# A change to a kernel

A Trainium2 kernel in raw Bass. Each change is traced through the code before it is run; then its result is given, and at the end why.

## The inputs

From the reference program:

~~~python
kernel_name = 'mk_gnn_preln_d2_gnn_r8_20d13c'
~~~

The reference program's inputs, by name, type and shape:

~~~text
x: float32 [1250, 512]
src: int32 [20000]
dst: int32 [20000]
L0_gnn_norm1_g: float32 [512]
L0_gnn_norm1_b: float32 [512]
L0_gnn_norm2_g: float32 [512]
L0_gnn_norm2_b: float32 [512]
L0_gnn_W_conv: float32 [512, 512]
L0_gnn_b_conv: float32 [512]
L0_gnn_Wq: float32 [512, 512]
L0_gnn_Wk: float32 [512, 512]
L0_gnn_Wv: float32 [512, 512]
L0_gnn_Wo: float32 [512, 512]
L0_gnn_proj: float32 [256, 64]
L1_gnn_eps: float32 []
L1_gnn_W1: float32 [512, 1024]
L1_gnn_b1: float32 [1024]
L1_gnn_g1: float32 [1024]
L1_gnn_be1: float32 [1024]
L1_gnn_W2: float32 [1024, 512]
L1_gnn_b2: float32 [512]
L1_gnn_g2: float32 [512]
L1_gnn_be2: float32 [512]
~~~

## The kernel

This version passes the check below. Parts that the changes do not touch are left out, as marked.

~~~python
from contextlib import ExitStack
import concourse.bass as bass
from concourse import mybir
F32 = mybir.dt.float32
F32R = mybir.dt.float32r
F16 = mybir.dt.float16
F8 = mybir.dt.float8e4
I32 = mybir.dt.int32
U8 = mybir.dt.uint8
ALU = mybir.AluOpType
ACT = mybir.ActivationFunctionType
AX = mybir.AxisListType
P = 128
KIB = 1024
N, D, HID, E = 1250, 512, 1024, 20000
# ... lines 16 to 18 left out
T = 10
L = N // T
FB = D // P
# ... lines 22 to 43 left out
Y_OF = [next(j for j, (a, b) in enumerate(Y_TILES) if a <= i < b) for i in range(T)]
# ... lines 45 to 50 left out
NPAR = sum(n for _, n in PARAMS)
PAR0 = {}
for _n, _k in PARAMS:
    PAR0[_n] = sum(k for _, k in PARAMS[:len(PAR0)])
# ... lines 55 to 69 left out
LAST_COLS = {"A32": (850, 300), "A33": (1150, 100)}
END_COLS = [(0, 500), (500, 500), (1000, 250)]
def u_cols(f):
    return END_COLS if f == FB - 1 else COLS
def unit_cols(name):
# ... lines 75 to 81 stand in the diff
    "", "G1 G3 G5 G7 G9 A00 A20 A01 A21", "K0 N1 D1 TA0", "K1 F1 TA1", "PT Q1 WO0", "Q0 N0 WO1",
    "hT0 hT2 hT4 hT6 hT8 P MX0 MX1 MX2 MX3 KV0 KV1 KV2 KV3 O0 O1 O2 O3",
    "hT1 hT3 hT5 hT7 hT9 FR V0 V1 G0 G2 G4 G6 G8 D0 A10 D2 A30 A11"))
    for name in names.split()}
LAST_BANKS = (6, 4, 0, 1, 2, 3, 7, 5)
assert len(LAST_BANKS) == len(LAST)
def plan_banks():
    place, used = {}, [0] * 8
    def take(name, bank):
        place[name] = (bank, used[bank])
        used[bank] += 1
    for slot in SLOTS:
        for name in slot:
            if name in PAIR_BANKS:
                for bank in PAIR_BANKS[name]:
                    take(f"{name}.{bank % 2}", bank)
            elif name in LONE_BANKS:
                take(name, LONE_BANKS[name])
            if name == "K0":
                take("firsts", 7)
                take("chosen1", 5)
# ... lines 103 to 111 stand in the diff
            take(f"x{i}", 6)
        take(f"g{i}", 7)
    take("B20", 6)
    for n, (f, c) in enumerate(A1_REST[1:]):
        take(f"B{f}{c}", n)
    n = 5
    for b in range(HB):
        for c in range(NC):
            take(f"Z{b}{c}", n % 8)
            n += 1
    n = 0
    for f in range(FB):
        for c in range(NC):
            take(f"U{f}{c}", n % 6)
            n += 1
        for j in range(len(OUT_TILES) if f < FB - 1 else 0):
            take(f"out{f}{j}", 6 + (3 * f + j) % 2)
    for j, bank in enumerate(END_BANKS):
        take(f"out{FB - 1}{j}", bank)
# ... lines 131 to 140 left out
PLACE = plan_banks()
class Own:
    def __init__(self, eng, sem):
        self.eng, self.sem, self.n = eng, sem, 0
    def mark(self, ins):
        self.n += 1
        ins.then_inc(self.sem, 1)
        return self.n
    def after(self, n):
        self.eng.wait_ge(self.sem, n)
    def step(self, ins):
        self.after(self.mark(ins))
def gnn_kernel(nc, x, src, dst, params, eps, w_conv, wq, wk, wv, wo, proj, w1, w2, out):
    with ExitStack() as ctx:
        sems = {}
        def sem(name):
            if name not in sems:
                sems[name] = ctx.enter_context(nc.semaphore(name))
            return sems[name]
        def place(name, shape, dt, kib):
            pad = nc.sbuf_tensor(name + "_at", [P, int(kib * KIB)], U8)
            pad.__enter__()
            it = nc.sbuf_tensor(name, shape, dt)
            t = it.__enter__()
            it.__exit__(None, None, None)
            pad.__exit__(None, None, None)
            return t
# ... lines 168 to 174 left out
        ident = place("ident", [P, P], F32, 4.5)
# ... lines 176 to 184 left out
        sqr = place("sqr", [P, FB, D], F32, 100)
# ... lines 186 to 190 left out
        granule = place("granule", [P, GPR], F16, 6.6875)
        irregular = place("irregular", [1, 1], I32, 6.90625)
        neg_bc = place("neg_bc", [P, FB], F32, 6.9375)
        falls = place("falls", [L, 1], F16, 7)
# ... lines 195 to 201 stand in the diff
        mv_row = place("mv_row", [L, T, 2], F32, 86.90625)
        bn_tmp = place("bn_tmp", [P, 2, HB], F32, 87)
        bn_s = place("bn_s", [P, HB], F32, 87.09375)
        bn_t = place("bn_t", [P, HB], F32, 87.125)
        ln_tmp = place("ln_tmp", [L, 2, T], F32, 87.15625)
        var_eps = place("var_eps", [P, HB], F32, 7.65625)
        ln_s = place("ln_s", [L, T], F32, 87.25)
        ln_b = place("ln_b", [L, T], F32, 87.3125)
# ... lines 210 to 219 left out
        hh = place("hh", [L, T, D], F16, 45)
        hl = place("hl", [L, T, D], F16, 55)
        hT = place("hT", [P, FB, N], F32, 65)
        ring = place("ring", [P, 2, JOBS, CPL], F16, 112.75)
        S = place("S", [P, 2, JOBS, P], F16, 116.75)
# ... lines 225 to 228 left out
        edges_of = [place(f"edges_of{c}", [P, CHUNKS, w], F16, at) for c, ((_, w), at) in enumerate(zip(COLS, (125.75, 127.53125, 151)))]
# ... lines 230 to 248 left out
        def x_tile(i):
            return x_in[i // 2][:, i % 2, :]
# ... lines 251 to 270 left out
        x1 = place("x1", [L, T, D], F32, 154)
# ... lines 272 to 283 left out
        hring1 = place("hring1", [L, 3, D], F32, 146)
        first_rows = place("first_rows", [L, 2, D // 2], F32, 152)
# ... lines 286 to 290 left out
        banks = [ctx.enter_context(nc.psum_tensor(f"bank{i}", [P, 512], F32)) for i in range(8)]
        full = [sem(f"full{i}") for i in range(8)]
        free = [sem(f"free{i}") for i in range(8)]
        def open_group(eng, name):
            bank, turn = PLACE[name]
            if turn:
                eng.wait_ge(free[bank], turn)
            return banks[bank]
        def close_group(ins, name):
            ins.then_inc(full[PLACE[name][0]], 1)
        def read_group(eng, name):
            bank, turn = PLACE[name]
            eng.wait_ge(full[bank], turn + 1)
            return banks[bank]
        def free_group(ins, name):
            ins.then_inc(free[PLACE[name][0]], 1)
# ... lines 307 to 343 left out
        def _(sp):
            def key_weights(half):
                cols = slice(half * D // 2, (half + 1) * D // 2)
                sp.dma_start(wB[:, :, cols], w_t(wk)[:, :, cols]).then_inc(sem(f"d_wk{half}"), 16)
# ... lines 348 to 361 left out
            sp.dma_start(eps_col[:], eps.broadcast_to([P, 1])).then_inc(sem("d_par"), 16)
# ... lines 363 to 375 left out
            for half in range(2):
                sp.dma_start(w2_s[half][:], w_t(w2)[:, 4 * half:4 * half + 4, :]).then_inc(sem(f"d_w2{half}"), 16)
            sp.wait_ge(full[PLACE["WO1"][0]], PLACE["WO1"][1] + 1)
            sp.wait_ge(sem("s_w1l"), 2)
            for half in range(2):
                for r in ROWS:
                    sp.dma_start(x1[r, 5 * half:5 * half + 5, :], x_t[5 * half:5 * half + 5].rearrange("t l d -> l t d")[r])\
                      .then_inc(sem(f"d_x1{half}"), 16)
# ... lines 384 to 390 left out
        def _(pool):
# ... lines 392 to 418 left out
            def row_scales(i, n, done):
                s, b = ln_s[:, i:i + n], ln_b[:, i:i + n]
                own.step(pool.tensor_tensor(s, ln_tmp[:, 0, i:i + n], minus_half[0:L, 0:n], ALU.pow))
                pool.tensor_tensor(b, ln_tmp[:, 1, i:i + n], s, ALU.mult).then_inc(done, 1)
            def inverse_root(k, done):
                pool.tensor_tensor(bn_tmp[:, 1, k:k + 1], var_eps[:, k:k + 1], minus_half[:, 0:1], ALU.pow).then_inc(done, 1)
            def batch_scales(k, n, g, b, done):
                s, t = bn_s[:, k:k + n], bn_t[:, k:k + n]
                own.step(pool.tensor_tensor(bn_tmp[:, 1, k:k + n], var_eps[:, k:k + n], minus_half[:, 0:n], ALU.pow))
                own.step(pool.tensor_tensor(s, bn_tmp[:, 1, k:k + n], g, ALU.mult))
                own.step(pool.tensor_tensor(bn_tmp[:, 0, k:k + n], mv_f[:, k:k + n, 0], s, ALU.mult))
                pool.tensor_tensor(t, b, bn_tmp[:, 0, k:k + n], ALU.subtract).then_inc(done, 1)
# ... lines 431 to 434 left out
            own.step(pool.tensor_scalar(wcol[:, 1:2], wcol[:, 0:1], 1e-30, None, ALU.add))
# ... lines 436 to 439 left out
            factor = wscale[:, 0:1].broadcast_to([P, FB])
            pool.tensor_tensor(bn_0[:, 0, :], bn_s[:, 0:FB], factor, ALU.mult).then_inc(sem("s_bn0"), 1)
            pool.tensor_tensor(bn_0[:, 1, :], bn_t[:, 0:FB], factor, ALU.mult).then_inc(sem("s_bn0"), 1)
            def normed(i):
# ... lines 444 to 448 left out
                pool.wait_ge(free[PLACE[f"hT{i}"][0]], PLACE[f"hT{i}"][1] + 1)
                for f in range(FB):
                    ins = pool.tensor_scalar(hn[:, i % 2, f, :], hT[:, f, i * L:(i + 1) * L], s[:, f:f + 1], b[:, f:f + 1],
                                             ALU.mult, ALU.add)
# ... lines 453 to 456 left out
            for layer in range(2):
                pool.wait_ge(sem(f"s_mean_w{layer}"), 1)
                m, s = mean_w[layer], scale_w[layer]
                own.step(pool.tensor_scalar(m[:, 1:2], m[:, 0:1], 1e-30, None, ALU.add))
                pool.tensor_tensor(s[:, 0:1], m[:, 1:2], minus_half[:, 0:1], ALU.pow).then_inc(sem(f"s_scale_w{layer}"), 1)
            for f in range(FB - 1):
                pool.wait_ge(sem("s_mv2"), f + 1)
# ... lines 464 to 479 stand in the diff
                nonlocal n
                for f, ci in order:
                    c0, w = COLS[ci]
                    pool.wait_ge(sem("s_agh1"), n + 1)
                    pool.tensor_tensor(agg_lo[:, f, c0:c0 + w], aggf[:, n % 4, 0:w],
                                       agg_hi[:, f, c0:c0 + w], ALU.subtract)\
# ... lines 486 to 489 left out
            def low_z(b):
                pool.wait_ge(sem("s_ah"), b + 1)
                pool.tensor_tensor(a_lo[:, b, :], zr[:, b % 2, :], a_hi[:, b, :], ALU.subtract)\
# ... lines 493 to 504 left out
        def _(act):
# ... lines 506 to 511 left out
            def copy(o, i, scale=1.0):
                return act.activation(o, i, ACT.Copy, scale=scale)
            def rows_T(i):
                ps = read_group(act, f"hT{i}")
                free_group(copy(hT[:, :, i * L:(i + 1) * L],
                                ps[:, 0:FB * L].rearrange("p (f l) -> p f l", f=FB)), f"hT{i}")
            def rows(i):
                x_landed(act, i)
                act.wait_ge(sem("s_rs"), i + 1)
                act.activation(hring[:, i % HR, :], x_tile(i), ACT.Relu,
                               bias=ln_b[:, i:i + 1], scale=ln_s[:, i:i + 1]).then_inc(sem("s_h"), 1)
            SCALE = float(DH) ** -0.25
            def attention(name):
# ... lines 525 to 538 left out
                elif name in ("Q0", "Q1", "K0", "K1"):
                    a, f = "QK".index(name[0]), 2 * int(name[1])
                    ps = read_group(act, name)[:].rearrange("p (f n) -> p f n", f=2)
                    copy(tqk[:, a, f:f + 2, :], ps, SCALE).then_inc(sem("s_tqk"), 1)
                    free_group(act.activation(sq[:, a, f:f + 2, :], ps, ACT.Square, scale=SCALE), name)
                elif name[:2] == "MX":
# ... lines 545 to 555 left out
                    for j, h in enumerate(heads_of(name)):
                        act.wait_ge(sem("s_ek"), h + 1)
                        act.sem_inc(free[PLACE[f"UK{g}.{j}"][0]], 1)
                        act.activation(kf[:, h % 4], kf[:, h % 4], ACT.Identity, bias=keps[:, 0:1], scale=1.0 / 16)\
                           .then_inc(sem("s_kf"), 1)
                elif name[:2] == "UQ":
# ... lines 562 to 566 left out
                    for j, h in enumerate(heads_of(name)):
# ... lines 568 to 573 left out
                        act.sem_inc(free[PLACE[f"UQ{g}.{j}"][0]], 1)
# ... lines 575 to 598 left out
            def weight_squares(layer, half):
                raw_w, junk = ((w1_s, sq1), (w2_s, sq2))[layer]
                act.wait_ge(sem(f"d_w{layer + 1}{half}"), 16)
                if half:
                    act.wait_ge(sem(f"s_ssq_w{layer}"), half)
                act.activation(junk[:], raw_w[half][:], ACT.Square, accum_out=ssq_w[layer][:, half:half + 1])\
                   .then_inc(sem(f"s_ssq_w{layer}"), 1)
            def weight_mean(layer):
                name = f"F{layer + 1}"
                ps = read_group(act, name)
                copy(mean_w[layer][:, 0:1], ps[:, 0:1], 1.0 / (D * HID)).then_inc(sem(f"s_mean_w{layer}"), 1)
                act.wait_ge(sem(f"s_mean_w{layer}"), 1)
                act.sem_inc(free[PLACE[name][0]], 1)
# ... lines 612 to 616 left out
            def conv_high(i):
                ps = read_group(act, f"G{i}")
                copy(hh[:, i, :], ps[0:L, :]).then_inc(sem("s_gh"), 1)
# ... lines 620 to 645 left out
            for t in range(len(SLOTS)):
                for name in [n for n in SLOTS[t] if not late(n)] if t else ():
                    if name == "FR":
                        ps = read_group(act, name)
                        copy(wcol[:, 0:1], ps[:, 0:1], 1.0 / D).then_inc(sem("s_fr"), 1)
                        act.wait_ge(sem("s_fr"), 1)
                        act.sem_inc(free[PLACE[name][0]], 1)
# ... lines 653 to 666 left out
                if t < NW:
                    act.wait_ge(sem("s_win"), t + 1)
                    copy(at_of(AT, t), counts_of(t)).then_inc(sem("s_at"), 1)
# ... lines 670 to 682 left out
            for half in range(2):
                weight_squares(1, half)
            weight_mean(1)
            for half in range(2):
                weight_high(1, half)
            for f in range(FB):
                act.wait_ge(sem("s_bn2"), f + 1)
                for y0, y1 in ([(0, N)], [(0, N)], [(0, L), (L, N)], Y_PIECES[1:])[f]:
                    y = hT[:, f, y0:y1]
                    act.activation(y, y, ACT.Identity, bias=bn_t[:, f:f + 1], scale=bn_s[:, f:f + 1])\
                       .then_inc(sem("s_yna"), 1)
            def rows_T1(i):
                ps = read_group(act, f"g{i}")
                if i == 0:
                    act.wait_ge(sem("s_agg_terms"), 1)
# ... lines 698 to 708 stand in the diff
                    act.wait_ge(sem("s_x1h"), i - 2)
                    act.wait_ge(sem("s_hlb"), i - 2)
                    act.wait_ge(full[7], PLACE[f"g{i - 3}"][1] + 1)
# ... lines 712 to 724 stand in the diff
            n = 0
            def high_agg1(order):
                nonlocal n
                for f, ci in order:
                    c0, w = COLS[ci]
                    act.wait_ge(sem("s_agf1"), n + 1)
                    copy(agg_hi[:, f, c0:c0 + w], aggf[:, n % 4, 0:w]).then_inc(sem("s_agh1"), 1)
# ... lines 732 to 734 left out
            def z_out(b, ci):
# ... lines 736 to 738 left out
                ps = read_group(act, f"Z{b}{ci}")
# ... lines 740 to 743 left out
                free_group(ins, f"Z{b}{ci}")
# ... lines 745 to 757 left out
            def u_out(f, ci):
                c0, w = u_cols(f)[ci]
                ps = read_group(act, f"U{f}{ci}")
# ... lines 761 to 764 left out
                free_group(ins, f"U{f}{ci}")
            def u_norm(f):
# ... lines 767 to 769 left out
                if f == FB - 1:
                    for ci in range(NC):
                        bank, turn = PLACE[f"U{f}{ci}"]
                        act.wait_ge(free[bank], turn + 1)
                for j, (t0, t1) in enumerate(out_tiles(f)):
                    if f == FB - 1 and j in END_DVE:
                        continue
# ... lines 777 to 786 left out
            for n, j in enumerate(END_ORDER):
# ... lines 788 to 790 left out
        def _(dve):
            own = Own(dve, sem("own_dve"))
            dve.memset(edge[96:L, :, EROW:], PAD_DST).then_inc(sem("s_pad"), 1)
            def row_terms(i):
                dve.tensor_scalar(ln_tmp[:, 0, i:i + 1], mv_row[:, i, 1:2], LN_EPS, None, ALU.add)
# ... lines 796 to 803 stand in the diff
            dve.wait_ge(sem("d_dst"), 16 * len(EDGE_LOADS))
            own.step(dve.tensor_copy(keys[:], edge[:, 0, 0:EROW + GRAN:GRAN]))
            own.step(dve.memset(keys[0:1, 0:1], -1.0))
            dve.wait_ge(sem("s_from"), 1)
            own.step(dve.tensor_tensor(below[:], lane_from[0:L].unsqueeze(1).broadcast_to([L, GPR + 1, LANES]),
                                       keys[:].unsqueeze(2).broadcast_to([L, GPR + 1, LANES]), ALU.is_gt))
            dve.tensor_tensor(first[:, :, 0:LANES], below[:, 0:GPR, :], below[:, 1:, :], ALU.subtract)\
# ... lines 811 to 813 left out
            def irregular_flag():
                ps = read_group(dve, "firsts")
                own.mark(dve.memset(from_row[:, LANES:], float(EROW * L // GRAN - 1)))
                own.mark(dve.tensor_copy(from_row[:, 0:LANES], ps[0:1, 0:LANES]))
                own.step(dve.tensor_copy(n_falls[:], ps[0:1, P:P + 1]))
                dve.sem_inc(free[PLACE["firsts"][0]], 1)
                own.step(dve.tensor_tensor(span_row[:], from_row[:, 1:], from_row[:, 0:LANES], ALU.subtract))
                own.step(dve.tensor_reduce(longest[:, 0:1], span_row[:], AX.X, ALU.max))
                own.step(dve.tensor_scalar(longest[:, 1:2], longest[:, 0:1], float(REACH - 1), None, ALU.is_gt))
                own.step(dve.tensor_tensor(irregular[:], longest[:, 1:2], n_falls[:], ALU.add))
                dve.sem_inc(sem("s_flag"), 1)
            def twice(a):
                return a.unsqueeze(2).broadcast_to([P, CHUNKS * LANES, 2])
            ps = read_group(dve, "chosen1")[:, 0:CHUNKS * LANES]
            own.step(dve.tensor_scalar(tile16[:], ps, float(L // 2), 1.0 / L, ALU.subtract, ALU.mult))
            free_group(dve.scalar_tensor_tensor(lane2[:], twice(tile16[:]), float(-L), twice(ps), ALU.mult, ALU.add), "chosen1")
            ps = read_group(dve, "chosen0")[:, 0:CHUNKS * LANES]
            own.step(dve.scalar_tensor_tensor(code2[:], twice(ps), float(T), twice(tile16[:]), ALU.mult, ALU.add))
            dve.wait_ge(free[PLACE["chosen1"][0]], PLACE["chosen1"][1] + 1)
            def local_destinations():
                free_group(dve.tensor_scalar(dst2[:], twice(ps), float(TILE_BASE // T), None, ALU.add), "chosen0")
            def edges_of_destinations():
                dve.wait_ge(free[PLACE["chosen0"][0]], PLACE["chosen0"][1] + 1)
# ... lines 837 to 858 left out
            def attention(name):
                if name == "P":
                    ps = read_group(dve, name)
                    free_group(dve.tensor_copy(diag[:], ps[:, 0:32].rearrange("p (a n h) -> p a h n", a=2, n=2)), name)
                    dve.wait_ge(free[PLACE[name][0]], PLACE[name][1] + 1)
                elif name[:2] == "UK":
# ... lines 865 to 868 left out
                    dve.sem_inc(sem("s_kmax"), 1)
                elif name[:2] == "MX":
# ... lines 871 to 874 left out
                    dve.sem_inc(free[PLACE[name][0]], 1)
                    dve.scalar_tensor_tensor(nbk[:, 2 * g:2 * g + 2, :], diag[:, 1, 2 * g:2 * g + 2, :], -1.0,
                                             kmaxall[:, 2 * g:2 * g + 2].unsqueeze(2).broadcast_to([P, 2, 2]),
                                             ALU.mult, ALU.subtract).then_inc(sem("s_nbk"), 1)
                elif name[:2] == "UQ":
                    for j, h in enumerate(heads_of(name)):
                        ps = read_group(dve, f"{name}.{j}")
                        own.step(dve.tensor_reduce(qmax[:, h, :], ps[:].rearrange("p (n m) -> p n m", n=2), AX.X, ALU.max))
                        dve.scalar_tensor_tensor(nbq[:, h, :], diag[:, 0, h, :], -1.0, qmax[:, h, :],
                                                 ALU.mult, ALU.subtract).then_inc(sem("s_nbq"), 1)
# ... lines 885 to 895 left out
                elif name[:2] == "DX":
# ... lines 897 to 900 left out
                    with dve.If_lt(none_r, flag_r):
                        far.step(dve.tensor_scalar(d, ps, 1.0, wscale[:, 0:1], ALU.max, ALU.mult))
                        far.step(dve.reciprocal(d, d))
                        dve.sem_inc(free[PLACE[name][0]], 1)
                    with dve.Else():
                        dve.sem_inc(free[PLACE[name][0]], 1)
                    dve.end_ifs()
                elif name[0] == "D":
# ... lines 909 to 911 left out
                    dve.wait_ge(free[PLACE[name][0]], PLACE[name][1] + 1)
                    own.step(dve.tensor_scalar(d, d, 1.0, wscale[:, 0:1], ALU.max, ALU.mult))
                    n_deg[0] = own.mark(dve.reciprocal(d, d))
                elif name[:2] == "WO":
# ... lines 916 to 922 left out
                    dve.sem_inc(free[PLACE[name][0]], 1)
            n_deg = [0]
            def weight_low(layer, half):
                dve.wait_ge(sem(f"s_w{layer + 1}h"), half + 1)
# ... lines 927 to 929 left out
                dve.scalar_tensor_tensor(lo[:, ks, :], raw_w[half][:], scale_w[layer][:, 0:1], hi[:, ks, :],
                                         ALU.mult, ALU.subtract).then_inc(sem(f"s_w{layer + 1}l"), 1)
            def aggregate_terms():
# ... lines 933 to 939 left out
                dve.sem_inc(sem("s_agg_terms"), 1)
            def undo_terms():
# ... lines 942 to 947 left out
                dve.sem_inc(sem("s_undo"), 1)
            def feature_stats(f, ci, ap):
                return dve.bn_stats(st_f[:, f, ci, :], ap)
            def tile_stats(i):
# ... lines 952 to 955 left out
                for k in range(a, b):
                    dve.wait_ge(free[PLACE[f"hT{k}"][0]], PLACE[f"hT{k}"][1] + 1)
                for f in range(FB):
                    own.mark(dve.bn_stats(st_1[:, f, group, :], hT[:, f, a * L:b * L]))
            def normed_parts(i):
# ... lines 961 to 964 left out
                dve.tensor_tensor(hn_lo[:, i % 2], hn[:, i % 2], hn_hi[:, i % 2], ALU.subtract).then_inc(sem("s_hns"), 1)
# ... lines 966 to 969 left out
            made = dve.alloc_register("groups_made")
# ... lines 971 to 973 left out
            def low_counts(t):
# ... lines 975 to 978 left out
                with dve.Else():
                    dve.wait_ge(sem("s_win"), t + 1)
                    dve.sem_inc(sem(f"s_lo{t % 2}"), 1)
            far = Own(dve, sem("own_far"))
            def further_edges(t):
                with dve.If_lt(none_r, flag_r):
# ... lines 985 to 991 left out
                    with dve.Fori(0, EROW // FAR) as i:
                        dve.wait_ge(sem("s_grp"), dve.snap(made, min_val=1, max_val=1 << 20))
# ... lines 994 to 1006 left out
            def mean_rows(name):
# ... lines 1008 to 1014 left out
                if name in RAW:
                    dve.wait_ge(free[PLACE[name][0]], PLACE[name][1] + 1)
# ... lines 1017 to 1019 left out
                else:
                    ps = read_group(dve, name)
                    free_group(dve.tensor_tensor(tmp, ps[:, 0:w], rdb[:, c0:c0 + w], ALU.mult), name)
                    dve.wait_ge(free[PLACE[name][0]], PLACE[name][1] + 1)
# ... lines 1024 to 1056 left out
            for t in range(NW):
# ... lines 1058 to 1066 left out
                for name in SLOTS[t - 1] if t else ():
                    if name[:2] == "hT":
                        tile_stats(int(name[2]))
                        if name == f"hT{T - 1}":
                            own.after(own.n)
                            for f in range(FB):
                                own.mark(dve.bn_aggr(mv_f[:, f, :], st_1[:, f, 0:len(STAT_TILES)].rearrange("p c s -> p (c s)")))
                            own.after(own.n)
                            feature_terms(0, FB).then_inc(sem("s_mv1"), 1)
                if t == SPLIT_AT:
                    dve.wait_ge(sem("s_wch"), 1)
                    dve.scalar_tensor_tensor(wC_lo[:], wC[:], wscale[:, 0:1], wC_hi[:], ALU.mult, ALU.subtract)\
# ... lines 1079 to 1092 left out
            def last_scales(k, g, b, root, done, meanwhile=lambda: None):
                taken = own.mark(dve.scalar_tensor_tensor(bn_tmp[:, 0, k:k + 1], mv_f[:, k, 0:1], -1.0, g, ALU.mult, ALU.mult))
                meanwhile()
                dve.wait_ge(root, 1)
                own.mark(dve.tensor_tensor(bn_s[:, k:k + 1], bn_tmp[:, 1, k:k + 1], g, ALU.mult))
                own.after(taken)
                own.step(dve.scalar_tensor_tensor(bn_t[:, k:k + 1], bn_tmp[:, 1, k:k + 1], bn_tmp[:, 0, k:k + 1], b,
                                                  ALU.mult, ALU.add))
                dve.sem_inc(done, 1)
# ... lines 1102 to 1147 stand in the diff
                c0, w = COLS[ci]
                if k == 0:
                    dve.wait_ge(free[7], PLACE["g9"][1] + 1)
                ps = read_group(dve, f"B{f}{ci}")
                if k >= 4:
                    dve.wait_ge(sem("s_agl1"), k - 3)
                ins = dve.scalar_tensor_tensor(aggf[:, k % 4, 0:w], ps[:, 0:w], agg_terms[:, 1:2],
                                               hT[:, f, c0:c0 + w], ALU.mult, ALU.add).then_inc(sem("s_agf1"), 1)
                dve.wait_ge(sem("s_agf1"), k + 1)
                dve.sem_inc(free[PLACE[f"B{f}{ci}"][0]], 1)
            def z_stats(b, ci):
                c0, w = COLS[ci]
                bank, turn = PLACE[f"Z{b}{ci}"]
                dve.wait_ge(free[bank], turn + 1)
                own.mark(feature_stats(b, ci, zr[:, b % 2, c0:c0 + w]))
# ... lines 1163 to 1165 left out
            for b in range(HB):
# ... lines 1167 to 1173 left out
                own.after(own.n)
                own.step(feature_moments(b))
                feature_terms(b, 1).then_inc(sem("s_mvz"), 1)
            for ci, (c0, w) in enumerate(COLS):
# ... lines 1178 to 1180 left out
                dve.tensor_tensor(a_lo[:, HB - 1, c0:c0 + w], z, hi, ALU.subtract)\
                   .then_inc(sem("s_al_last"), 1)
            dve.wait_ge(sem("s_x1h"), T)
            def out_added(f, j):
                dve.sem_inc(free[PLACE[f"out{f}{j}"][0]], 1)
                dve.sem_inc(sem("s_out"), 1)
# ... lines 1187 to 1200 left out
            for f in range(FB):
                for ci in range(NC):
                    c0, w = u_cols(f)[ci]
                    bank, turn = PLACE[f"U{f}{ci}"]
                    if f < FB - 1:
                        dve.wait_ge(free[bank], turn + 1)
# ... lines 1207 to 1228 left out
            for ci in range(NC):
                bank, turn = PLACE[f"U{f}{ci}"]
                dve.wait_ge(free[bank], turn + 1)
            for j in END_DVE:
                t0, t1 = END_TILES[j]
                dve.tensor_scalar(orr[:, f % 2, t0 * L:t1 * L], ur[:, f % 2, t0 * L:t1 * L], bn_s[:, f:f + 1],
                                  bn_t[:, f:f + 1], ALU.mult, ALU.add).then_inc(sem(f"s_e{j}"), 1)
            out_add(f, END_ORDER)
        @block.tensor
        def _(pe):
            def mm(o, l, r, start, stop):
                return pe.matmul(o, l, r, start=start, stop=stop, skip_group_check=True)
            def keep_busy(n, ps):
                for _ in range(n):
                    mm(ps[:, 0:COLS[0][1]], ones16[:], ones16[:, 0:1].broadcast_to([P, COLS[0][1]]), True, True)
# ... lines 1244 to 1266 left out
            def turn_rows(i, rows, slots, h_done, name):
                pe.wait_ge(sem(h_done), i + 1)
                ps = open_group(pe, name)
                for f in range(FB):
                    ins = pe.transpose(ps[:, f * L:(f + 1) * L], rows[:, i % slots, f * P:(f + 1) * P], ident[0:L, 0:L])
                close_group(ins, name)
# ... lines 1273 to 1293 left out
            def released(name):
                bank, turn = PLACE[name]
                pe.wait_ge(free[bank], turn + 1)
# ... lines 1297 to 1299 left out
            def attention(name):
# ... lines 1301 to 1312 left out
                if name[:2] == "DX":
# ... lines 1314 to 1323 left out
                    with pe.Else():
                        pe.sem_inc(full[PLACE[name][0]], 1)
# ... lines 1326 to 1514 left out
            def count(ps, t, j, start, stop):
                k = j // CHUNKS
                return mm(ps[:, k * CPL:(k + 1) * CPL], S[:, t % 2, j, :], ring[:, t % 2, j, :], start, stop)
            for t in range(NW):
                for name in SLOTS[t]:
# ... lines 1520 to 1524 left out
                    keep_busy(SPARE.get(name, 0), banks[0])
# ... lines 1526 to 1532 left out
                ps = banks[COUNT_BANK[t]]
# ... lines 1534 to 1536 left out
                with pe.If_lt(none_r, flag_r):
                    count(ps, t, JOBS - 1, False, True).then_inc(sem("s_grp"), 1)
                    mm(ps[:, 0:CODES], zeros16[0:L, 0:1].broadcast_to([L, P]), iota_code[0:L, :], True, False)
                    far_ring = ring[0:L, t % 2].rearrange("p (j k) n -> p j (k n)", j=FAR)
                    with pe.Fori(0, EROW // FAR):
                        pe.reg_add(seen, seen, 1)
                        pe.wait_ge(sem("s_hotx"), pe.snap(seen, min_val=1, max_val=1 << 20))
                        for j in range(FAR):
                            ins = mm(ps[:, 0:CODES], S[0:L, t % 2, j, :], far_ring[:, j, :], False, False)
                        ins.then_inc(sem("s_grp"), 1)
                    mm(ps[:, 0:1], ones16[0:L, :], zeros16[0:L, 0:1], False, True).then_inc(sem("s_win"), 1)
                with pe.Else():
                    pe.sem_inc(sem("s_grp"), 1)
                    count(ps, t, JOBS - 1, False, True).then_inc(sem("s_win"), 1)
                pe.end_ifs()
# ... lines 1552 to 1561 stand in the diff
                    ps = open_group(pe, name) if k == 0 else banks[PLACE[name][0]]
                    fs = slice(f * P, (f + 1) * P)
                    mm(ps[:, 0:w], hh[:, k, fs], AT[:, k, c0:c0 + w], k == 0, False)
                    ins = mm(ps[:, 0:w], hl[:, k, fs], AT[:, k, c0:c0 + w], False, k == T - 1)
                    if k == T - 1:
                        close_group(ins, name)
            def rest_first(tiles):
# ... lines 1569 to 1578 stand in the diff
                        c0, w = COLS[ci]
                        fs = slice(f * P, (f + 1) * P)
                        for k in range(T):
                            for h in (hh, hl):
                                mm(banks[PLACE[f"B{f}{ci}"][0]][:, 0:w], h[:, k, fs], ATlo[:, k, c0:c0 + w], False, False)
                pe.end_ifs()
            def y_done(i, f):
                if f == FB - 1 and i == 0:
                    pe.wait_ge(sem("s_ynd"), 1)
                else:
                    pe.wait_ge(sem("s_yna"), (1, 2, 3 if i == 0 else 4, 4 + Y_OF[i])[f])
# ... lines 1590 to 1621 stand in the diff
                aggregate("B", (2, 3), ci)
            pe.wait_ge(sem("s_w1l"), 2)
            for b in range(HB):
                for ci in range(NC):
                    c0, w = COLS[ci]
                    if b == 0:
                        pe.wait_ge(sem("s_agl1"), len(A1_FIRST) + 2 * (ci + 1))
                    ps = open_group(pe, f"Z{b}{ci}")
                    bs = slice(b * P, (b + 1) * P)
                    ins = split3(ps, w, (lambda k: w1_hi[:, k, bs], lambda k: w1_lo[:, k, bs]),
                                 (lambda k: agg_hi[:, k, c0:c0 + w], lambda k: agg_lo[:, k, c0:c0 + w]), range(FB))
                    close_group(ins, f"Z{b}{ci}")
            def out_rows(f, pieces):
                for j in pieces:
# ... lines 1636 to 1640 left out
                    ps = open_group(pe, f"out{f}{j}")
                    for i in range(t0, t1):
                        ins = pe.transpose(ps[0:L, (i - t0) * P:(i - t0 + 1) * P],
                                           orr[:, f % 2, i * L:(i + 1) * L], ident[:])
                    close_group(ins, f"out{f}{j}")
            for f in range(FB):
                fs = slice(f * P, (f + 1) * P)
                if f == 0:
                    pe.wait_ge(sem("s_w2l"), 2)
                    for k in range(HB):
                        for ci in range(NC):
# ... lines 1652 to 1656 left out
                            ps = open_group(pe, f"U{f}{ci}") if k == 0 else banks[PLACE[f"U{f}{ci}"][0]]
# ... lines 1658 to 1696 left out
~~~

## The check

Each version is built for the chip and then run in the instruction-level simulator with its race detector on. The run must end, and the outputs must be finite and agree with the reference within bounds. A version can fail by a data race, a semaphore race, a deadlock, NaN or inf, wrong values, a read of memory that it has not written, or a refusal by the build. The simulator fills memory that was never written with NaN and refuses most reads of bytes that still belong to an earlier tile.

## Change 1, to the kernel above

~~~diff
--- before.py
+++ after.py
@@ -75,7 +75,8 @@
     return LAST_COLS.get(name, COLS[min(int(name[2]), NC - 1)])
 A1_FIRST = [(f, c) for f in (0, 1) for c in range(NC)]
 A1_REST = [(f, c) for c in range(NC) for f in (2, 3)]
-FIRST_TILES = 2
+EARLY = 3 * D // 4
+X0_PARTS = (("x0", slice(0, EARLY)), ("x0_last", slice(EARLY, D)))
 STAT_TILES = [(0, 4), (4, 8), (8, 9), (9, 10)]
 PAIR_BANKS = {f"UK{g}": (2, 3) for g in range(4)} | {f"{u}{g}": (4, 5) for g in range(4) for u in ("UQ", "QT")}
 LONE_BANKS = {name: bank for bank, names in enumerate((
@@ -103,9 +104,10 @@
                 take("chosen0", 4)
     for name, bank in zip(LAST, LAST_BANKS):
         take(name, bank)
+    take("x0", 6)
+    take("x0_last", 5)
     for n, (f, c) in enumerate(A1_FIRST):
         take(f"B{f}{c}", n)
-    take("x0", 6)
     take("x1", 7)
     for i in range(T):
         if i >= 2:
@@ -195,7 +197,7 @@
         keys = place("keys", [L, GPR + 1], F16, 7.03125)
         n_falls = place("n_falls", [1, 1], F32, 7.0625)
         longest = place("longest", [1, 2], F32, 7.09375)
-        st_row = place("st_row", [L, 2, 6], F32, 7.46875)
+        st_row = place("st_row", [L, 2, 2, 6], F32, 7.46875)
         att255 = place("att255", [P, FB], F32, 7.5625)
         st_f = place("st_f", [P, HB, NC + 1, 6], F32, 85.5)
         mv_f = place("mv_f", [P, HB, 2], F32, 86.84375)
@@ -464,16 +466,22 @@
                 batch_scales(f, 1, pcol("n2g", f), pcol("n2b", f), sem("s_bn2"))
             pool.wait_ge(sem("s_mv2"), FB)
             inverse_root(FB - 1, sem("s_root2"))
-            def add_rows(i):
+            def later_low(i):
+                columns = slice(D // 2, D)
                 pool.wait_ge(sem("s_hb"), i + 1)
                 pool.wait_ge(sem("s_hhb"), i + 1)
+                pool.tensor_tensor(hl[:, i, columns], hring1[:, i % 3, columns], hh[:, i, columns], ALU.subtract)\
+                    .then_inc(sem("s_hlb"), 1)
+            def add_rows(i):
+                pool.wait_ge(sem("s_hl_first"), i + 1)
                 pool.tensor_tensor(x1[:, i, :], x1[:, i, :], hring1[:, i % 3, :], ALU.add).then_inc(sem("s_x1h"), 1)
             for i in range(T):
                 pool.wait_ge(sem("s_mvb"), i + 1)
                 row_scales(i, 1, sem("s_rsb"))
-                if i >= 2:
-                    add_rows(i - 2)
-            add_rows(T - 2)
+                if i:
+                    later_low(i - 1)
+                    add_rows(i - 1)
+            later_low(T - 1)
             add_rows(T - 1)
             n = 0
             def low_agg1(order):
@@ -698,11 +706,13 @@
                 free_group(act.activation(hT[:, :, i * L:(i + 1) * L],
                                           ps[:, 0:FB * L].rearrange("p (f l) -> p f l", f=FB),
                                           ACT.Identity, scale=agg_terms[:, 3:4]), f"g{i}")
-            ps = read_group(act, "x0")
             act.wait_ge(sem("s_x0_stats"), 1)
-            copy(x1[:, 0, :], ps[0:L, :]).then_inc(sem("s_x0"), 1)
-            act.wait_ge(sem("s_x0"), 1)
-            act.sem_inc(free[PLACE["x0"][0]], 1)
+            for name, columns in X0_PARTS:
+                ps = read_group(act, name)
+                free_group(copy(x1[:, 0, columns], ps[0:L, 0:columns.stop - columns.start]), name)
+            for name, _ in X0_PARTS:
+                act.wait_ge(free[PLACE[name][0]], PLACE[name][1] + 1)
+            act.sem_inc(sem("s_x0"), 1)
             for i in range(T):
                 act.wait_ge(sem("s_rsb"), i + 1)
                 if i >= 3:
@@ -712,13 +722,9 @@
                 def normed_rows(o, columns, done):
                     act.activation(o[:, columns], x1[:, i, columns], ACT.Relu,
                                    bias=ln_b[:, i:i + 1], scale=ln_s[:, i:i + 1]).then_inc(sem(done), 1)
-                if i < FIRST_TILES:
-                    normed_rows(hh[:, i, :], slice(0, D // 2), "s_hh_first")
-                    normed_rows(hh[:, i, :], slice(D // 2, D), "s_hhb")
-                    normed_rows(hring1[:, i % 3, :], slice(0, D), "s_hb")
-                else:
-                    normed_rows(hring1[:, i % 3, :], slice(0, D), "s_hb")
-                    normed_rows(hh[:, i, :], slice(0, D), "s_hhb")
+                normed_rows(hh[:, i, :], slice(0, D // 2), "s_hh_first")
+                normed_rows(hh[:, i, :], slice(D // 2, D), "s_hhb")
+                normed_rows(hring1[:, i % 3, :], slice(0, D), "s_hb")
                 if i:
                     rows_T1(i - 1)
             rows_T1(T - 1)
@@ -796,8 +802,8 @@
                 return dve.tensor_scalar(ln_tmp[:, 1, i:i + 1], mv_row[:, i, 0:1], -1.0, None, ALU.mult)
             def row_stats(i):
                 x_landed(dve, i)
-                own.step(dve.bn_stats(st_row[:, i % 2, :], x_tile(i)))
-                own.step(dve.bn_aggr(mv_row[:, i, :], st_row[:, i % 2, :]))
+                own.step(dve.bn_stats(st_row[:, i % 2, 0, :], x_tile(i)))
+                own.step(dve.bn_aggr(mv_row[:, i, :], st_row[:, i % 2, 0, :]))
                 row_terms(i).then_inc(sem("s_mv"), 1)
             for i in range(3):
                 row_stats(i)
@@ -1102,46 +1108,48 @@
             k, y = FB - 1, hT[:, FB - 1, 0:L]
             last_scales(k, pcol("n2g", k), pcol("n2b", k), sem("s_root2"), sem("s_bn2"))
             dve.tensor_scalar(y, y, bn_s[:, k:k + 1], bn_t[:, k:k + 1], ALU.mult, ALU.add).then_inc(sem("s_ynd"), 1)
-            def first_low(i):
+            half = slice(0, D // 2)
+            def first_rows_of(i):
                 dve.wait_ge(sem("s_rsb"), i + 1)
                 if i == 0:
                     dve.wait_ge(sem("s_x0"), 1)
-                half = slice(0, D // 2)
-                own.step(dve.tensor_scalar(first_rows[:, i, :], x1[:, i, half], ln_s[:, i:i + 1], ln_b[:, i:i + 1],
-                                           ALU.mult, ALU.add))
+                own.mark(dve.scalar_tensor_tensor(first_rows[:, i % 2, :], x1[:, i, half], ln_s[:, i:i + 1],
+                                                  ln_b[:, i:i + 1].broadcast_to([L, D // 2]), ALU.mult, ALU.add))
+                return own.n
+            def first_low(i, made):
+                own.after(made)
                 dve.wait_ge(sem("s_hh_first"), i + 1)
-                dve.scalar_tensor_tensor(hl[:, i, half], first_rows[:, i, :], 0.0, hh[:, i, half], ALU.max, ALU.subtract)\
+                dve.scalar_tensor_tensor(hl[:, i, half], first_rows[:, i % 2, :], 0.0, hh[:, i, half], ALU.max, ALU.subtract)\
                    .then_inc(sem("s_hl_first"), 1)
-            def low_rows(i):
-                dve.wait_ge(sem("s_hb"), i + 1)
-                dve.wait_ge(sem("s_hhb"), i + 1)
-                columns = slice(D // 2 if i < FIRST_TILES else 0, D)
-                dve.tensor_tensor(hl[:, i, columns], hring1[:, i % 3, columns], hh[:, i, columns], ALU.subtract)\
-                   .then_inc(sem("s_hlb"), 1)
+            def half_stats(i, n):
+                own.mark(dve.bn_stats(st_row[:, i % 2, n, :], x1[:, i, n * D // 2:(n + 1) * D // 2]))
+            def moments(i):
+                own.after(own.n)
+                own.step(dve.bn_aggr(mv_row[:, i, :], st_row[:, i % 2].rearrange("p c s -> p (c s)")))
+                row_terms(i).then_inc(sem("s_mvb"), 1)
             for i in range(T):
                 if i % 5 == 0:
                     dve.wait_ge(sem(f"d_x1{i // 5}"), 32)
+                if i == 0:
+                    for n, (name, columns) in enumerate(X0_PARTS):
+                        ps = read_group(dve, name)
+                        own.mark(dve.bn_stats(st_row[:, 0, n, :], ps[0:L, 0:columns.stop - columns.start]))
+                    own.after(own.n)
+                    dve.sem_inc(sem("s_x0_stats"), 1)
+                    moments(0)
+                    continue
                 ps = read_group(dve, f"x{i}")
-                if i == 0:
-                    dve.bn_stats(st_row[:, 0, :], ps[0:L, :]).then_inc(sem("s_x0_stats"), 1)
-                    dve.wait_ge(sem("s_x0_stats"), 1)
-                    own.step(dve.bn_aggr(mv_row[:, 0, :], st_row[:, 0, :]))
-                    row_terms(0).then_inc(sem("s_mvb"), 1)
-                    continue
-                ins = dve.tensor_tensor(x1[:, i, :], ps[0:L, :], x1[:, i, :], ALU.add)
-                free_group(ins, f"x{i}")
-                if 0 < i <= FIRST_TILES:
-                    first_low(i - 1)
+                free_group(dve.tensor_tensor(x1[:, i, :], ps[0:L, :], x1[:, i, :], ALU.add), f"x{i}")
+                if i == 1:
+                    first_low(0, first_rows_of(0))
                 dve.wait_ge(free[PLACE[f"x{i}"][0]], PLACE[f"x{i}"][1] + 1)
-                own.step(dve.bn_stats(st_row[:, i % 2, :], x1[:, i, :]))
-                own.step(dve.bn_aggr(mv_row[:, i, :], st_row[:, i % 2, :]))
-                row_terms(i).then_inc(sem("s_mvb"), 1)
-                if i == FIRST_TILES:
-                    for k in range(i):
-                        low_rows(k)
-                elif i > FIRST_TILES:
-                    low_rows(i - 1)
-            low_rows(T - 1)
+                half_stats(i, 0)
+                made = first_rows_of(i - 1) if i > 1 else None
+                half_stats(i, 1)
+                if i > 1:
+                    first_low(i - 1, made)
+                moments(i)
+            first_low(T - 1, first_rows_of(T - 1))
             undo_terms()
             own.after(own.n)
             for k, (f, ci) in enumerate(A1_FIRST + A1_REST):
@@ -1552,10 +1560,7 @@
             for name in SLOTS[NW] + LAST:
                 attention(name)
             def agg1_rows(k):
-                if k < FIRST_TILES:
-                    pe.wait_ge(sem("s_hl_first"), k + 1)
-                else:
-                    pe.wait_ge(sem("s_hlb"), k + 1)
+                pe.wait_ge(sem("s_hl_first"), k + 1)
                 for f, ci in A1_FIRST:
                     c0, w = COLS[ci]
                     name = f"B{f}{ci}"
@@ -1569,10 +1574,12 @@
                 f, ci = A1_REST[0]
                 ps, fs = open_group(pe, f"B{f}{ci}"), slice(f * P, (f + 1) * P)
                 c0, w = COLS[ci]
+                pe.wait_ge(sem("s_hlb"), tiles)
                 for k in range(tiles):
                     mm(ps[:, 0:w], hh[:, k, fs], AT[:, k, c0:c0 + w], k == 0, False)
                     mm(ps[:, 0:w], hl[:, k, fs], AT[:, k, c0:c0 + w], False, False)
             def agg1_extra():
+                pe.wait_ge(sem("s_hl_first"), T)
                 pe.wait_ge(sem("s_hlb"), T)
                 with pe.If_lt(none_r, flag_r):
                     for f, ci in A1_FIRST:
@@ -1590,32 +1597,34 @@
             spare = open_group(pe, "B02")
             keep_busy(6, spare)
             for i in range(T):
-                ps = open_group(pe, f"x{i}")
                 if i == 0:
                     pe.wait_ge(sem("d_x10"), 32)
-                    mm(ps[0:L, :], ident[0:L, 0:L], x1[:, 0, :], True, False)
-                for f in range(FB):
-                    y_done(i, f)
-                    if i == 0:
-                        ins = mm(ps[0:L, f * P:(f + 1) * P], hT[:, f, 0:L], ident[:], False, f == FB - 1)
-                    else:
+                    for name, columns in X0_PARTS:
+                        mm(open_group(pe, name)[0:L, 0:columns.stop - columns.start], ident[0:L, 0:L], x1[:, 0, columns], True, False)
+                    for f in range(FB):
+                        y_done(i, f)
+                        name, columns = X0_PARTS[f * P >= EARLY]
+                        c = f * P - columns.start
+                        ins = mm(banks[PLACE[name][0]][0:L, c:c + P], hT[:, f, 0:L], ident[:], False, (f + 1) * P == columns.stop)
+                        if (f + 1) * P == columns.stop:
+                            close_group(ins, name)
+                else:
+                    ps = open_group(pe, f"x{i}")
+                    for f in range(FB):
+                        y_done(i, f)
                         ins = pe.transpose(ps[0:L, f * P:(f + 1) * P], hT[:, f, i * L:(i + 1) * L], ident[:])
-                close_group(ins, f"x{i}")
+                    close_group(ins, f"x{i}")
                 if i < 3:
-                    keep_busy(6 if i else 4, spare)
-                if 2 <= i < 2 + FIRST_TILES:
+                    keep_busy((4, 5, 1)[i], spare)
+                if i >= 2:
                     agg1_rows(i - 2)
                     turn_rows(i - 2, hring1, 3, "s_hb", f"g{i - 2}")
-                elif i >= 2:
-                    turn_rows(i - 2, hring1, 3, "s_hb", f"g{i - 2}")
-                    agg1_rows(i - 2)
-            for i in (T - 2, T - 1):
-                if i == T - 1:
-                    rest_first(i)
-                turn_rows(i, hring1, 3, "s_hb", f"g{i}")
-                if i == T - 1:
-                    agg1_extra()
-                agg1_rows(i)
+            agg1_rows(T - 2)
+            turn_rows(T - 2, hring1, 3, "s_hb", f"g{T - 2}")
+            rest_first(T - 1)
+            turn_rows(T - 1, hring1, 3, "s_hb", f"g{T - 1}")
+            agg1_extra()
+            agg1_rows(T - 1)
             aggregate("B", (2,), 0, summed=T - 1)
             aggregate("B", (3,), 0)
             for ci in range(1, NC):
~~~

### Trace

1. Hunks in order.
 - Constants: `FIRST_TILES` goes, `EARLY` = 384 and `X0_PARTS` (x0: 0..384, x0_last: 384..512) come.
 - `plan_banks`: x0 (bank 6) and x0_last (bank 5) are taken before the B groups.
 - `st_row` grows to [L,2,2,6].
 - Pool: new `later_low` writes hl columns 256..512 and raises s_hlb; `add_rows` now waits s_hl_first and runs one tile behind, not two.
 - ACT: x0 is copied in two parts; every tile is normed as hh first half, hh second half, hring1.
 - DVE: `row_stats` indexing; `first_low` now runs for all ten tiles; `low_rows` goes; stats come in halves.
 - PE: `agg1_rows` waits only s_hl_first; `rest_first` and `agg1_extra` gain waits; x0 is built in two banks; agg1 and turn change order.

2. Space of `st_row`. It starts at 7.46875 KiB = byte 7648. Its size is 2*2*6*4 = 96 bytes, so it ends at 7744, which is 7.5625 KiB, where `att255` starts. Against the printed neighbours it fits exactly. Some placements are left out, so a small tensor in the old gap cannot be excluded from the page.

3. Bank 5. A1_FIRST gives B00..B12 banks 0..5, so B12 now follows x0_last on bank 5. Does every wait shift with it? `open_group`, `read_group` and `free_group` all use PLACE. x0_last is closed once by PE (f=3) and freed once by ACT's copy; DVE reads it without freeing. PE opens it after the LAST group on bank 5 is freed. That group's matmuls precede on PE, and its readers feed the normalisation. B12 opens at i=2 in `agg1_rows(0)`, after ACT's free. No cycle there.

4. x0 matmuls. The identity matmul on bank 6 has start=True over 384 columns, and on bank 5 over 128. The Trainium skill's PSUM page says a starting matmul clears the bits of its whole bank in the quadrants written; the two groups lie in different banks, so neither clears the other. f=0,1,2 give c = 0,128,256, and (2+1)*128 = 384 closes x0. f=3 has `f * P >= EARLY` true, c = 0, and 512 closes x0_last. Each outputs [125,128] from hT[:, f, 0:125]. Every column is written once by identity and added once.

5. Readers of x0. DVE waits full[6], runs bn_stats on 384 columns, waits full[5], runs 128, waits on own.n, then raises s_x0_stats. ACT waits that before any read, so the engines do not meet in either bank; PE is then in bank 7 (x1) or 2 (spare), and x2 needs free[6]. ACT overwrites x1[:,0,columns] only after full for that part, behind PE's read of those columns. s_x0 follows waits on both frees. The 384/128 split needs count-weighted aggregation; STAT_TILES already aggregates pieces of 500, 500, 125 and 125 rows, and each record has six values, so unequal pieces are handled.

6. DVE trips.
 - i=1: x1 row added, `first_rows_of(0)` after s_rsb>=1 and s_x0, `first_low(0)` after its mark and s_hh_first>=1, wait on the free, two half stats, `moments(1)`.
 - i=5: add, wait free, half stats 0, `first_rows_of(4)` (slot 0), half stats 1, `first_low(4)`, moments.
 - After the loop: tile 9 in slot 1.

 The slices are `n * D // 2` = 0, 256 and 256, 512. Is slot i%2 of first_rows rewritten before `first_low(i-2)` has read it? Between them `moments` steps bn_aggr, a later instruction on the strict FIFO VectorE queue, and waits for its completion. bn_aggr reads 12 values after own.after. The read-after-write through first_rows is held by `own.after(made)`.

7. Names. `made` was a register in the same DVE function and is now rebound. Its printed user, `further_edges`, uses it for the window loop `for t in range(NW)`, which is traced earlier; the printed later code does not use it. `half`, read by the closures, is not rebound between definition and the last call in the contiguous hunk.

8. Operands. `scalar_tensor_tensor` with x1, ln_s pointer and ln_b broadcast to [125,256] starts all SBUF inputs at partition 0, so the quadrant rule holds. Pool's subtraction touches SBUF only, with the operand form `low_agg1` uses. `first_low` takes max with 0 then subtracts hh: the relu residue, as before.

9. hring1 reuse. ACT at i=3 overwrites slot 0. Readers of tile 0: `later_low(0)` (s_hlb>=1), `add_rows(0)` (s_x1h>=1), the transpose g0 (full[7]). All three are waited on, and DVE no longer reads hring1, so the departed `low_rows` leaves no gap.

10. x1 update. `add_rows(i)` overwrites x1[i]. DVE's reads end before s_hl_first = i+1; ACT's end at s_hb = i+1, which `later_low(i)` waited on just before. Both are covered.

11. hl and hh at PE. `agg1_rows(k)` uses f=0,1, columns 0..256, covered by s_hl_first (itself after s_hh_first). `rest_first(9)` uses f=2 for k=0..8, covered by `pe.wait_ge(sem("s_hlb"), tiles)` with 9. Tile 9 in the remaining aggregates follows `agg1_extra`'s s_hlb>=10, which also implies s_hhb. Pool's and DVE's hl writes are disjoint columns.

12. Deadlock. PE at i=5 waits s_hl_first 4: DVE trip 4, `first_low(3)`, needs ACT trip 3, which needs s_rsb 4, s_x1h 1, s_hlb 1 and g0, turned at PE i=2. Pool trip 4 waits s_mvb 5 from DVE trip 4, which needs nothing from pool's later work. At the tail, `agg1_rows(8)` needs DVE trip 9 (x9 already closed) and ACT trip 8, which needs g5 and, through its predecessors, rows_T1(6) with g6; both precede. `rest_first` needs `later_low(8)` from pool trip 9, after moments(9), and bank 6 freed from x9. `agg1_extra` needs `first_low(9)` and `later_low(9)`; ACT trip 9 needs rows_T1(7) with g7, turned at PE i=9. ACT's rows_T1(8) comes after tile 9's norms, and g8 is already turned. The chain only goes back to earlier work.

13. Semaphores. s_hlb has Pool as its sole producer, s_hl_first DVE, s_x0 ACT; each count reaches 10, 10 and 1. ACT's waits on free[6] and free[5] cannot be met by other increments, since x2 and B12 are opened only after ACT's copies have freed those banks.

14. Weighing: no fault found. The riskiest new access is PE's read of hl halves made by two engines, closed by the s_hl_first wait in `agg1_rows` and the s_hlb waits in `rest_first` and `agg1_extra`. The remaining doubt is the unseen neighbours of `st_row`. The forecast is that the version passes.

Verdict before the run: it passes the check (chance of passing: 83 in 100).

### Result

The version passed the check. It also gave the right result on a Trainium2 chip.

## Why change 1 passed

A near version failed with a data race:

~~~text
PsumBankConflict: PSUM bank conflict (core 0): PE WRITE(bank6) and the earlier DVE READ(bank6) both use PSUM bank 6, partitions 0-31, and nothing orders them: the earlier instruction is DVE instruction #285 and engine PE is only synchronized with DVE instructions through #284.
Prior Instruction I-2769 : DVE BNStats wait:S[s_x0_early]>=1 out=[dt.float32@st_row_set:[[24, 125], [1, 6]]] in=[dt.float32@bank6_set:[[512, 125], [1, 384]]]  update:S[own_dve]++1
[cut]
~~~

From that version to this one (the hunks that bear on the fault; one other is left out):

~~~diff
--- before.py
+++ after.py
@@ -77,4 +77,5 @@
 A1_REST = [(f, c) for c in range(NC) for f in (2, 3)]
 EARLY = 3 * D // 4
+X0_PARTS = (("x0", slice(0, EARLY)), ("x0_last", slice(EARLY, D)))
 STAT_TILES = [(0, 4), (4, 8), (8, 9), (9, 10)]
 PAIR_BANKS = {f"UK{g}": (2, 3) for g in range(4)} | {f"{u}{g}": (4, 5) for g in range(4) for u in ("UQ", "QT")}
@@ -104,7 +105,8 @@
     for name, bank in zip(LAST, LAST_BANKS):
         take(name, bank)
+    take("x0", 6)
+    take("x0_last", 5)
     for n, (f, c) in enumerate(A1_FIRST):
         take(f"B{f}{c}", n)
-    take("x0", 6)
     take("x1", 7)
     for i in range(T):
@@ -705,9 +707,11 @@
                                           ps[:, 0:FB * L].rearrange("p (f l) -> p f l", f=FB),
                                           ACT.Identity, scale=agg_terms[:, 3:4]), f"g{i}")
-            ps = read_group(act, "x0")
             act.wait_ge(sem("s_x0_stats"), 1)
-            copy(x1[:, 0, :], ps[0:L, :]).then_inc(sem("s_x0"), 1)
-            act.wait_ge(sem("s_x0"), 1)
-            act.sem_inc(free[PLACE["x0"][0]], 1)
+            for name, columns in X0_PARTS:
+                ps = read_group(act, name)
+                free_group(copy(x1[:, 0, columns], ps[0:L, 0:columns.stop - columns.start]), name)
+            for name, _ in X0_PARTS:
+                act.wait_ge(free[PLACE[name][0]], PLACE[name][1] + 1)
+            act.sem_inc(sem("s_x0"), 1)
             for i in range(T):
                 act.wait_ge(sem("s_rsb"), i + 1)
@@ -1128,12 +1132,12 @@
                     dve.wait_ge(sem(f"d_x1{i // 5}"), 32)
                 if i == 0:
-                    dve.wait_ge(sem("s_x0_early"), 1)
-                    own.mark(dve.bn_stats(st_row[:, 0, 0, :], banks[PLACE["x0"][0]][0:L, 0:EARLY]))
-                ps = read_group(dve, f"x{i}")
-                if i == 0:
-                    dve.bn_stats(st_row[:, 0, 1, :], ps[0:L, EARLY:D]).then_inc(sem("s_x0_stats"), 1)
-                    dve.wait_ge(sem("s_x0_stats"), 1)
+                    for n, (name, columns) in enumerate(X0_PARTS):
+                        ps = read_group(dve, name)
+                        own.mark(dve.bn_stats(st_row[:, 0, n, :], ps[0:L, 0:columns.stop - columns.start]))
+                    own.after(own.n)
+                    dve.sem_inc(sem("s_x0_stats"), 1)
                     moments(0)
                     continue
+                ps = read_group(dve, f"x{i}")
                 free_group(dve.tensor_tensor(x1[:, i, :], ps[0:L, :], x1[:, i, :], ALU.add), f"x{i}")
                 if i == 1:
@@ -1593,17 +1598,21 @@
             keep_busy(6, spare)
             for i in range(T):
-                ps = open_group(pe, f"x{i}")
                 if i == 0:
                     pe.wait_ge(sem("d_x10"), 32)
-                    mm(ps[0:L, :], ident[0:L, 0:L], x1[:, 0, :], True, False)
-                for f in range(FB):
-                    y_done(i, f)
-                    if i == 0:
-                        ins = mm(ps[0:L, f * P:(f + 1) * P], hT[:, f, 0:L], ident[:], False, f == FB - 1)
-                    else:
+                    for name, columns in X0_PARTS:
+                        mm(open_group(pe, name)[0:L, 0:columns.stop - columns.start], ident[0:L, 0:L], x1[:, 0, columns], True, False)
+                    for f in range(FB):
+                        y_done(i, f)
+                        name, columns = X0_PARTS[f * P >= EARLY]
+                        c = f * P - columns.start
+                        ins = mm(banks[PLACE[name][0]][0:L, c:c + P], hT[:, f, 0:L], ident[:], False, (f + 1) * P == columns.stop)
+                        if (f + 1) * P == columns.stop:
+                            close_group(ins, name)
+                else:
+                    ps = open_group(pe, f"x{i}")
+                    for f in range(FB):
+                        y_done(i, f)
                         ins = pe.transpose(ps[0:L, f * P:(f + 1) * P], hT[:, f, i * L:(i + 1) * L], ident[:])
-                    if i == 0 and (f + 1) * P == EARLY:
-                        ins.then_inc(sem("s_x0_early"), 1)
-                close_group(ins, f"x{i}")
+                    close_group(ins, f"x{i}")
                 if i < 3:
                     keep_busy((4, 5, 1)[i], spare)
~~~

The easiest place to break was the first tile's statistics, which start on 384 columns before the last 128 are ready. In the near version both parts shared bank 6: DVE's `bn_stats` of `banks[PLACE["x0"][0]][0:L, 0:EARLY]` waited only for `s_x0_early`, which PE raised after the third block, while PE's f=3 matmul went on writing the same bank. The message names this: a BNStats waiting `S[s_x0_early]>=1`, reading 384 columns, and a PE write to bank6, unordered. Disjoint columns did not help.

The rule is the PSUM page's and the message's: two engines must be ordered by bank and quadrant, not by address.

Here `take("x0_last", 5)` gives the last 128 columns their own bank. `X0_PARTS[f * P >= EARLY]` sends f=3 there, and `close_group(ins, name)` closes x0 at f=2, after PE's last write to bank 6 for that group. DVE's `read_group(dve, name)` waits for each bank's own close. Later PE writes to banks 6 and 5 (x2 and B12) wait for ACT's frees, and ACT copies only after `act.wait_ge(sem("s_x0_stats"), 1)`, which DVE raises after `own.after(own.n)`.

The trace in hindsight. The forecast was right. Steps 4 and 5 decided it: each part lies in its own bank, and reads follow that bank's close.

Step 12's "DVE trip 9 (x9 already closed)" holds: PE closes x9 before `agg1_rows(7)`, and so before `agg1_rows(8)`.

Step 2 recounts: 7648 + 96 = 7744 = 7.5625 KiB, the start of `att255`. The doubt about left-out placements is settled by the pass, for the simulator's checks. Step 5 rested the 384/128 weighting on `STAT_TILES`, whose pieces are 500, 500, 125 and 125 rows; the pass and the correct chip result settle that unequal pieces combine correctly. Step 3 partly guessed at the left-out LAST readers.

To carry over. When a reader is moved ahead of the end of a PSUM group, check whether PE still writes that bank and quadrants, whatever the columns; if it does, the part read early needs its own bank or quadrants, or an order against the later writes.
